# A change to a kernel

A Trainium2 kernel in raw Bass. Each change is traced through the code before it is run; then its result is given, and at the end why.

## The inputs

From the reference program:

~~~python
kernel_name = 'mk_flamingo_gated_d1_seqx_r8_6c934b'
~~~

The reference program's inputs, by name, type and shape:

~~~text
x: float32 [16, 128, 256]
ctx_2048: float32 [16, 128, 256]
mask_Bx1x2048_fk1: float32 [16, 1, 256]
g_xattn: float32 [1]
g_ffn: float32 [1]
L0_xattn_Wq: float32 [128, 128]
L0_xattn_bq: float32 [128]
L0_xattn_Wk: float32 [128, 128]
L0_xattn_bk: float32 [128]
L0_xattn_Wv: float32 [128, 128]
L0_xattn_bv: float32 [128]
L0_ffn_W_gate: float32 [16, 256]
L0_ffn_W_qkv: float32 [768, 256]
~~~

## The kernel

This version passes the check below. Parts that the changes do not touch are left out, as marked.

~~~python
from contextlib import ExitStack
import concourse.bass as bass
from concourse import mybir
F32 = mybir.dt.float32
BF16 = mybir.dt.bfloat16
ALU = mybir.AluOpType
ACT = mybir.ActivationFunctionType
AX = mybir.AxisListType
P = 128
LEVELS = 3
BANK = 512
EPS = 1e-5
NEG = 1000000.0
PAIRS = [(0, 0), (1, 0), (2, 0), (0, 1), (1, 1), (0, 2)]
Q_RUNS = [(0, 0, 3), (3, 0, 2), (5, 0, 1)]
K_RUNS = [(0, 0, 3), (3, 1, 2), (5, 2, 1)]
MAX_ROW = 96
ROWS = MAX_ROW + LEVELS
HALF = 64
RING = 4
LAG = 11
V_RING = 5
DMA = 16
class Batch:
    def __init__(self, c):
        self.c = c
    def __add__(self, n):
        return Batch(self.c + n)
    def times(self, f, extra=0):
        return f * self.c + extra
    def uses(self, f, extra=0, ring=2):
        return f * (self.c // ring) + extra
    @property
    def index(self):
        return self.c
    def slot(self, ring=2):
        return self.c % ring
def reached(eng, semaphore, b, per_batch, extra=0):
    if b.times(per_batch, extra) > 0:
        eng.wait_ge(semaphore, b.times(per_batch, extra))
class Chain:
    def __init__(self, eng, sem):
        self.eng, self.sem, self.n = eng, sem, 0
    def mark(self, instruction):
        instruction.then_inc(self.sem, 1)
        self.n += 1
        return self.n
    def passed(self, mark):
        self.eng.wait_ge(self.sem, mark)
    def __call__(self, instruction):
        self.passed(self.mark(instruction))
def flamingo_kernel(nc, x, ctx_in, mask, g_xattn, g_ffn, Wq, bq, Wk, bk, Wv, bv, W_gate, W_qkv, out):
    B, T, C = x.shape
    H = W_gate.shape[0]
    DX = T // H
    DF = C // H
    PT = C // P
    GROUPS = 4
    HP = H // 2
    NP = len(PAIRS)
    MAX_X = NP * (DX + 1)
    ROWS_X = MAX_X + LEVELS
    assert T == P and C == PT * P and ROWS_X <= HALF and NP * DF == MAX_ROW
    assert P // GROUPS >= 2 * DX + 2 and H == GROUPS * GROUPS
    XATTN_SCALE = float(DX) ** -0.5
    FFN_SCALE = float(DF) ** -0.5
    pairs = nc.dram_tensor("pairs", (B, 2, NP, DX, 2, HP, C), BF16).ap()
    aug_pairs = nc.dram_tensor("aug_pairs", (B, 2, NP, C), BF16).ap()
    qf_levels = nc.dram_tensor("qf_levels", (B, LEVELS, DF, H, T), BF16).ap()
    with ExitStack() as stack:
        def sb(name, shape, dt=F32):
            return stack.enter_context(nc.sbuf_tensor(name, shape, dt))
        def sem(name):
            return stack.enter_context(nc.semaphore(name))
        psum = stack.enter_context(nc.psum_tensor("psum", [P, 8, BANK], F32))
        BANK_PV, BANK_A, BANK_B, BANK_C = 4, 5, 6, 7
        bank_max = [0, BANK_A, BANK_B]
        BANK_D = 1
# ... lines 79 to 101 left out
        aug_r = sb("aug_r", [B, 2, C])
        aug_levels = sb("aug_levels", [B, 2, LEVELS, C], BF16)
        wfT = sb("wfT", [P, PT, 3 * C])
        wgT = sb("wgT", [P, PT, H])
# ... lines 106 to 114 left out
        qk_rest = sb("qk_rest", [P, 2, C])
        qk_levels = sb("qk_levels", [P, 2, 2, LEVELS, C], BF16)
        v_sum = sb("v_sum", [P, PT, P])
        v_cols = sb("v_cols", [P, V_RING, PT, H, 32])
        stacks = sb("stacks", [P, RING, 2, HP, C], BF16)
        qf_stack = sb("qf_stack", [ROWS, RING, H, T], BF16)
        one_rows = sb("one_rows", [LEVELS, HP * C], BF16)
        neg_max = sb("neg_max", [P, 2, 2, HP * PT])
        max_rest = sb("max_rest", [P, 2, HP * PT])
        max_levels = sb("max_levels", [P, 2, LEVELS, HP * PT], BF16)
        max_rows = sb("max_rows", [LEVELS * H * PT, P], BF16)
        probs = sb("probs", [P, 2, GROUPS, PT * C])
        pv_out = sb("pv_out", [P, 2 * C])
        recip = sb("recip", [P, 32])
        recip_g = sb("recip_g", [P, 32])
        attn_t = sb("attn_t", [P, PT, P])
        stats_f = sb("stats_f", [P, 6])
        meanvar_f = sb("meanvar_f", [P, 2])
        rstd_f = sb("rstd_f", [P, 2])
        xn_f = sb("xn_f", [P, C])
        xnT = sb("xnT", [P, PT, T])
        qf_f = sb("qf_f", [P, PT * T])
        qf_rest = sb("qf_rest", [P, PT * T])
        qf_lev = sb("qf_lev", [P, LEVELS, PT * T], BF16)
        logit = sb("logit", [P, H])
        top_neg = sb("top_neg", [P, 2])
        gate_e = sb("gate_e", [P, H])
        gate_sum = sb("gate_sum", [P, 2])
        rank = sb("rank", [P, H])
        rank_top = sb("rank_top", [P, 1])
        chosen = sb("chosen", [P, H])
        kv_sel = sb("kv_sel", [P, 2, H, DF])
        kv_one = sb("kv_one", [P, 2, DF])
        kf_rest = sb("kf_rest", [P, 2, DF])
        kf_rows = sb("kf_rows", [P, ROWS], BF16)
        vf_cols = sb("vf_cols", [P, RING, P // GROUPS])
        kf_stack = sb("kf_stack", [ROWS, RING, T], BF16)
        neg_max_f = sb("neg_max_f", [P, H])
        maxf_rest = sb("maxf_rest", [P, H])
        maxf_levels = sb("maxf_levels", [P, LEVELS * H], BF16)
        maxf_rows = sb("maxf_rows", [LEVELS * H, P], BF16)
        probs_f = sb("probs_f", [P, 2, H * T])
        pvf_out = sb("pvf_out", [P, BANK])
        recip_f = sb("recip_f", [P, H])
        recip_fg = sb("recip_fg", [P, H])
        y_f = sb("y_f", [P, C])
        S = {}
        for name in (
            "weights_in x_first x_second x_rest bias_in gates_in bv_in maskrow_in mask_in qkv_in "
            "const_ready pool_chain dve_chain fill_ready ones_in causal_ready w_transposed w_copied "
            "wf_transposed wf_copied "
            "bias_ordered bias_mm bias_copied tanh_done aug_ready maskT_mm maskcol_ready aug_written vcols_zero vcols_ready "
            "norm_stats rstd_ready xn_ready qk_mm v_mm qk_copied v_added qk_masked qk_high qk_resid qk_mid qk_low v_ready "
            "scores_max max_taken max_split maxT_mm maxT_copied scores_exp exp_done pv_done pv_copied "
            "outT_mm attn_normed attnT_mm x_updated "
            "f_stats f_rstd f_xn f_xnT_mm f_xnT f_kv_mm f_gq_mm f_logit f_gate_e f_selected f_q_copied f_q_high f_q_resid f_q_mid "
            "f_q_low f_kT_in f_kT_mm f_kT f_scores_max f_max_taken f_max_split f_maxT_mm f_maxT_copied f_scores_exp "
            "f_exp_done f_masked f_pv_done f_pv_copied f_outT_mm f_y_ready f_out_ready"
        ).split():
            S[name] = sem(name)
        in_loaded = [sem(f"in_loaded{i}") for i in range(RING)]
        levels_out = [sem(f"levels_out{i}") for i in range(2)]
        stack_in = [sem(f"stack_in{i}") for i in range(2)]
        max_in = [sem(f"max_in{i}") for i in range(2)]
        f_levels_out = [sem(f"f_levels_out{i}") for i in range(2)]
        f_stack_in = [sem(f"f_stack_in{i}") for i in range(2)]
        f_max_in = [sem(f"f_max_in{i}") for i in range(2)]
        out_written = sem("out_written")
        MAX_COLS = LEVELS * HP * PT
        LEVEL_DMAS = len(Q_RUNS) + len(K_RUNS)
        STACK_DMAS = 2 + 4
        def schedule(cross_step, causal_step):
            for s in range(-3, B + 2):
                cross_step(Batch(s))
            for s in range(1, B + 1):
                causal_step(Batch(s))
        def entering(s):
            if s.c == -1:
                return [(Batch(2), -6), (Batch(3), 0)]
            b = s + (3 if s.c < -1 else 4)
            return [(b, 0)] if live(b) else []
        JOIN = B + 1
        JOIN_HEAD = 11
        def joins(s, h, place):
            return s.c - JOIN >= -3 and h == (place if s.c - JOIN > -3 or place < JOIN_HEAD else H - 1)
        def moments_due(s):
            if s.c >= 0:
                return [s + 4] if live(s + 4) else []
            return {-3: [Batch(0), Batch(1)], -2: [Batch(2)], -1: [Batch(3)]}.get(s.c, [])
        def live(b):
            return 0 <= b.c < B
        def lagged(s, n, lag, per_batch):
            return (s + -1, n - lag + per_batch) if n < lag else (s, n - lag)
        block = stack.enter_context(nc.Block())
        @block.sync
        def _(sp):
            def load_x(first, last, signal):
                sp.dma_start(xs[:, first:last, :], x[first:last].rearrange("b t c -> t b c")).then_inc(signal, DMA)
            load_x(0, 2, S["x_first"])
            for n, w in enumerate((Wq, Wk, Wv)):
                sp.dma_start(w_rows[:, n, :], w).then_inc(S["weights_in"], DMA)
            for n, v in enumerate((bq, bk)):
                sp.dma_start(bias_rows[:, n, :], v.rearrange("(a n) -> a n", a=1)).then_inc(S["bias_in"], DMA)
            sp.dma_start(ctx[:, 0, :], ctx_in[0]).then_inc(in_loaded[0], DMA)
            sp.dma_start(mask_all[:, 0, :], mask[0].to_broadcast([P, C])).then_inc(in_loaded[0], DMA)
            sp.dma_start(mask_b[:, :], mask.rearrange("b a c -> (b a) c")).then_inc(S["mask_in"], DMA)
            sp.dma_start(bv_all[:, :], bv.rearrange("(a n) -> a n", a=1).to_broadcast([P, P])).then_inc(S["bv_in"], DMA)
            sp.dma_start(mask_rows[:, :], mask.rearrange("b a (t p) -> (b a t) p", p=P)).then_inc(S["maskrow_in"], DMA)
            for n, v in enumerate((g_xattn, g_ffn)):
                sp.dma_start(gates_in[:, n:n + 1], v.rearrange("(a n) -> a n", a=1).to_broadcast([P, 1]))\
                    .then_inc(S["gates_in"], DMA)
            sp.dma_start(ctx[:, 1, :], ctx_in[1]).then_inc(in_loaded[1], DMA)
            sp.dma_start(mask_all[:, 1, :], mask[1].to_broadcast([P, C])).then_inc(in_loaded[1], DMA)
            load_x(2, 4, S["x_second"])
            sp.wait_ge(S["fill_ready"], 1)
            for par in range(2):
                sp.dma_start(stacks[par * HALF + MAX_X:par * HALF + ROWS_X, :, 1, :, :],
                             one_rows[:, :].unsqueeze(1).to_broadcast([LEVELS, RING, HP * C])).then_inc(S["ones_in"], DMA)
            sp.wait_ge(S["aug_ready"], 1)
            for pair, level, n in Q_RUNS:
                sp.dma_start(aug_pairs[:, 0, pair:pair + n], aug_levels[:, 0, level:level + n]).then_inc(S["aug_written"], DMA)
            for pair, level, n in K_RUNS:
                sp.dma_start(aug_pairs[:, 1, pair:pair + n], aug_levels[:, 1, level:level + 1].to_broadcast([B, n, C]))\
                    .then_inc(S["aug_written"], DMA)
            def load_inputs(b):
                if not live(b):
                    return
                reached(sp, S["v_mm"], b, 1, 1 - RING)
                reached(sp, S["qk_masked"], b, 1, 1 - RING)
                sp.dma_start(ctx[:, b.slot(RING), :], ctx_in[b.index]).then_inc(in_loaded[b.slot(RING)], DMA)
                sp.dma_start(mask_all[:, b.slot(RING), :], mask[b.index].to_broadcast([P, C]))\
                    .then_inc(in_loaded[b.slot(RING)], DMA)
            def write_levels(b):
                if not live(b):
                    return
                sp.wait_ge(S["qk_low"], b.times(1, 1))
                for pair, level, n in Q_RUNS:
                    sp.dma_start(pairs[b.index][0, pair:pair + n].rearrange("n d r h c -> (d r h) n c"),
                                 qk_levels[:, b.slot(), 0, level:level + n, :]).then_inc(levels_out[b.slot()], DMA)
                for pair, level, n in K_RUNS:
                    sp.dma_start(pairs[b.index][1, pair:pair + n].rearrange("n d r h c -> (d r h) n c"),
                                 qk_levels[:, b.slot(), 1, level:level + 1, :].to_broadcast([P, n, C]))\
                        .then_inc(levels_out[b.slot()], DMA)
            def load_stack(b):
                if not live(b):
                    return
                sp.wait_ge(levels_out[b.slot()], b.uses(LEVEL_DMAS * DMA, LEVEL_DMAS * DMA))
                if b.c == 0:
                    sp.wait_ge(S["aug_written"], 2 * LEVELS * DMA)
                for par in range(2):
                    first = par * HALF
                    sp.dma_start(stacks[first:first + NP * DX, b.slot(RING)].rearrange("p s h c -> p s (h c)"),
                                 pairs[b.index][:, :, :, par].rearrange("s n d h c -> (n d) s (h c)"))\
                        .then_inc(stack_in[b.slot()], DMA)
                    first += NP * DX
                    for side in range(2):
                        sp.dma_start(stacks[first:first + NP, b.slot(RING), side],
                                     aug_pairs[b.index][side].unsqueeze(1).to_broadcast([NP, HP, C]))\
                            .then_inc(stack_in[b.slot()], DMA)
            def load_max(b):
                if not live(b):
                    return
                sp.wait_ge(S["maxT_copied"], b.times(1, 1))
                for par in range(2):
                    first = par * HALF + MAX_X
                    sp.dma_start(stacks[first:first + LEVELS, b.slot(RING), 0],
                                 max_rows[par * MAX_COLS:(par + 1) * MAX_COLS, :])\
                        .then_inc(max_in[b.slot()], DMA)
            def cross_step(s):
                load_max(s)
                if s.c < 0:
                    write_levels(s + 3)
                    load_stack(s + 3)
                elif s.c > 0:
                    load_stack(s + 2)
                if s.c >= 0:
                    write_levels(s + 3)
                load_inputs(s + 5)
                if s.c == -2:
                    load_x(4, B, S["x_rest"])
                if s.c == -1:
                    sp.dma_start(wqkv_rows[:, :, :], W_qkv.rearrange("(n p) c -> p n c", p=P)).then_inc(S["qkv_in"], DMA)
                    sp.dma_start(wgate_rows[:, :], W_gate).then_inc(S["qkv_in"], DMA)
                if joins(s, 0, 0):
                    causal_step(Batch(s.c - JOIN))
            def write_f_levels(b):
                if not live(b):
                    return
                sp.wait_ge(S["f_q_low"], b.times(1, 1))
                for t in range(PT):
                    n = DF // PT
                    sp.dma_start(qf_levels[b.index][:, t * n:(t + 1) * n].rearrange("l d h c -> (d h) l c"),
                                 qf_lev[:, :, t * T:(t + 1) * T]).then_inc(f_levels_out[b.slot()], DMA)
            def load_f_stack(b):
                if not live(b):
                    return
                sp.wait_ge(f_levels_out[b.slot()], b.uses(PT * DMA, PT * DMA))
                for pair, level, n in Q_RUNS:
                    sp.dma_start(qf_stack[pair * DF:(pair + n) * DF, b.slot(RING), :, :],
                                 qf_levels[b.index][level:level + n].rearrange("l d h c -> (l d) h c"))\
                        .then_inc(f_stack_in[b.slot()], DMA)
            def load_f_max(b):
                if not live(b):
                    return
                sp.wait_ge(S["f_maxT_copied"], b.times(1, 1))
                sp.dma_start(qf_stack[MAX_ROW:ROWS, b.slot(RING), :, :], maxf_rows[:, :])\
                    .then_inc(f_max_in[b.slot()], DMA)
            def store(b):
                if not live(b):
                    return
                sp.wait_ge(S["f_out_ready"], b.times(1, 1))
                sp.dma_start(out[b.index], xs[:, b.index, :]).then_inc(out_written, DMA)
            def causal_step(s):
                load_f_stack(s + 2)
                load_f_max(s + 1)
                write_f_levels(s + 3)
                store(s + -1)
            schedule(cross_step, causal_step)
            for i in range(2):
                sp.wait_ge(levels_out[i], B // 2 * LEVEL_DMAS * DMA)
                sp.wait_ge(f_levels_out[i], B // 2 * PT * DMA)
            sp.wait_ge(S["aug_written"], 2 * LEVELS * DMA)
            sp.wait_ge(out_written, B * DMA)
        @block.gpsimd
        def _(pool):
            chain = Chain(pool, S["pool_chain"])
# ... lines 341 to 347 left out
            def inverse_std(r, ready, signal, b):
                pool.wait_ge(ready, b.times(1, 1))
                nc.gpsimd.tensor_tensor(r[:, 1:2], r[:, 0:1], half_power[:, :], ALU.pow).then_inc(signal, 1)
            def fill_values():
                chain(nc.gpsimd.memset(v_cols[:, V_RING // 2:V_RING], 0.0))
                pool.wait_ge(S["vcols_zero"], 1)
                for n in range(V_RING):
                    for slot in range(2):
                        view = v_cols[:, n, :, :, :].rearrange("p t (r s j) x -> p (t r) s j x", s=2, j=GROUPS)
                        last = nc.gpsimd.memset(view[:, :, slot, :, 2 * DX + slot:2 * DX + slot + 1], 1.0)
                        last.then_inc(S["vcols_ready"], 1)
                pool.wait_ge(S["vcols_ready"], 2 * V_RING)
            def fill_causal():
                chain(nc.gpsimd.memset(causal_bf[:, :], 0.0))
                chain(nc.gpsimd.affine_select(out=causal_bf[:, :], in_=causal_bf[:, :], compare_op=ALU.is_ge, fill=-1e30,
                                              base=0, pattern=[[-1, P]], channel_multiplier=1))
                chain(nc.gpsimd.memset(vf_cols[:, :, :], 0.0))
                chain(nc.gpsimd.memset(vf_cols[:, :, DF:DF + 1], 1.0))
                for h in range(H):
                    nc.gpsimd.memset(first_head[:, h:h + 1], float(H - h))
                nc.gpsimd.memset(kf_rows[:, :], 1.0).then_inc(S["causal_ready"], 1)
            def cross_step(s):
                for b in moments_due(s):
                    inverse_std(rstd[:, b.slot(), :], S["norm_stats"], S["rstd_ready"], b)
                if s.c == -3:
                    fill_values()
                if s.c == -1:
                    fill_causal()
                for new, _ in entering(s):
                    levels = qk_levels[:, new.slot()]
                    pool.wait_ge(S["qk_copied"], new.times(2, 2))
                    pool.wait_ge(in_loaded[new.slot(RING)], new.uses(2 * DMA, 2 * DMA, RING))
                    nc.gpsimd.tensor_tensor(qk_f[:, :, :], qk_raw[:, :, :],
                                            mask_all[:, new.slot(RING), :].unsqueeze(1).to_broadcast([P, 2, C]),
                                            ALU.mult).then_inc(S["qk_masked"], 1)
                    pool.wait_ge(S["qk_high"], new.times(2, 2))
                    nc.gpsimd.tensor_tensor(qk_rest[:, :, :], qk_f[:, :, :], levels[:, :, 0, :], ALU.subtract)\
                        .then_inc(S["qk_resid"], 1)
                    pool.wait_ge(S["v_added"], new.times(1, 1))
                    if new.c == 0:
                        pool.wait_ge(S["maskcol_ready"], 1)
                    reached(pool, S["pv_done"], new, 4, 4 - 4 * V_RING)
                    for t in range(PT):
                        for slot in range(2):
                            dst = v_cols[:, new.slot(V_RING), t, :, :].rearrange("p (r s j) x -> p r s j x", s=2, j=GROUPS)
                            src = v_sum[:, t, :].rearrange("p (r s j d) -> p r s j d", s=2, j=GROUPS, d=DX)
                            col = mask_col[:, bass.ds(new.times(PT, t), 1)]
                            last = nc.gpsimd.tensor_tensor(
                                dst[:, :, slot, :, slot * DX:(slot + 1) * DX], src[:, :, slot, :, :],
                                col.unsqueeze(2).unsqueeze(3).to_broadcast([P, 2, GROUPS, DX]), ALU.mult)
                    last.then_inc(S["v_ready"], 1)
                    pool.wait_ge(S["qk_mid"], new.times(2, 2))
                    nc.gpsimd.tensor_tensor(levels[:, :, 2, :], qk_rest[:, :, :], levels[:, :, 1, :], ALU.subtract)\
                        .then_inc(S["qk_low"], 1)
                if joins(s, 0, 0):
                    causal_step(Batch(s.c - JOIN))
            def causal_step(s):
                before, new = s + -1, s + 3
                def mask_probs(b, n):
                    pool.wait_ge(S["f_exp_done"], b.times(4, n + 1))
                    part = probs_f[:, b.slot(), n * BANK:(n + 1) * BANK]
                    nc.gpsimd.affine_select(out=part, in_=part, compare_op=ALU.is_ge, fill=0.0, base=0,
                                            pattern=[[0, GROUPS], [1, T]], channel_multiplier=-1)\
                        .then_inc(S["f_masked"], 1)
                if live(new):
                    inverse_std(rstd_f, S["f_stats"], S["f_rstd"], new)
                if live(s):
                    for n in range(4):
                        mask_probs(s, n)
                if live(new):
                    pool.wait_ge(S["f_q_high"], new.times(1, 1))
                    nc.gpsimd.tensor_tensor(qf_rest[:, :], qf_f[:, :], qf_lev[:, 0, :], ALU.subtract)\
                        .then_inc(S["f_q_resid"], 1)
                    pool.wait_ge(S["f_q_mid"], new.times(1, 1))
                    nc.gpsimd.tensor_tensor(qf_lev[:, 2, :], qf_rest[:, :], qf_lev[:, 1, :], ALU.subtract)\
                        .then_inc(S["f_q_low"], 1)
                if live(before):
                    pool.wait_ge(S["f_y_ready"], before.times(1, 1))
                    nc.gpsimd.tensor_tensor(xs[:, before.index, :], y_f[:, :], xs[:, before.index, :], ALU.add)\
                        .then_inc(S["f_out_ready"], 1)
            schedule(cross_step, causal_step)
        @block.tensor
        def _(pe):
            mm = nc.tensor.matmul
            pe.wait_ge(S["weights_in"], 3 * DMA)
            pe.wait_ge(S["const_ready"], 2)
            for n in range(3):
                last = nc.tensor.transpose(psum[:, BANK_A, n * P:(n + 1) * P], w_rows[:, n, :], ident[:, :])
            last.then_inc(S["w_transposed"], 1)
            pe.wait_ge(S["bias_ordered"], 2)
            for n in range(2):
                last = mm(psum[:, BANK_B, n:n + 1], bias_perm[0:1, n, :], ones_row[0:1, 0:1], start=True, stop=True)
            last.then_inc(S["bias_mm"], 1)
            pe.wait_ge(S["w_copied"], 3)
            def turn_mask():
                pe.wait_ge(S["maskrow_in"], DMA)
                nc.tensor.transpose(psum[:, bank_max[0], 0:B * PT], mask_rows[:, :], ident[0:B * PT, 0:B * PT])\
                    .then_inc(S["maskT_mm"], 1)
            def project_qk(b, turned):
                pe.wait_ge(S["xn_ready"], b.times(1, 1))
                pe.wait_ge(in_loaded[b.slot(RING)], b.uses(2 * DMA, 2 * DMA, RING))
                if turned:
                    pe.wait_ge(S["maxT_copied"], turned.times(1, 1))
                reached(pe, S["v_added"], b, 1)
                mm(psum[:, BANK_C, 0:C], wT[:, 0, :], xn[:, :], start=True, stop=True)
                mm(psum[:, BANK_C, C:2 * C], wT[:, 1, :], ctx[:, b.slot(RING), :], start=True, stop=True)\
                    .then_inc(S["qk_mm"], 1)
            def project_v(b):
                pe.wait_ge(S["qk_copied"], b.times(2, 2))
                for t in range(PT):
                    last = mm(psum[:, BANK_C, t * P:(t + 1) * P], ctx[:, b.slot(RING), t * P:(t + 1) * P], wT[:, 2, :],
                              start=True, stop=True)
                last.then_inc(S["v_mm"], 1)
            def max_free(b, h):
                if h == 0:
                    pe.wait_ge(stack_in[b.slot()], b.uses(STACK_DMAS * DMA, STACK_DMAS * DMA))
                reached(pe, S["max_taken"], b, H, h + 1 - len(bank_max))
            def max_scores(b, h, t):
                first = h % 2 * HALF
                last = mm(psum[:, bank_max[b.times(H, h) % len(bank_max)], t * C:(t + 1) * C],
                          stacks[first:first + MAX_X, b.slot(RING), 0, h // 2, t * P:(t + 1) * P],
                          stacks[first:first + MAX_X, b.slot(RING), 1, h // 2, :], start=True, stop=True)
                if t == PT - 1:
                    last.then_inc(S["scores_max"], 1)
            def turn_max(b):
                pe.wait_ge(S["max_split"], b.times(1, 1))
                pe.wait_ge(S["v_added"], min(b.c + 4, B))
                if b.c == B - 1:
                    pe.wait_ge(S["f_q_copied"], 1)
                nc.tensor.transpose(psum[0:LEVELS * H * PT, BANK_C, 0:P // 2].bitcast(BF16),
                                    max_levels[:, :, :, :].rearrange("p r l x -> p (r l x)"),
                                    ident_bf[:, :]).then_inc(S["maxT_mm"], 1)
            def exp_free(b, h):
                if h == 0:
                    if b.c == 0:
                        pe.wait_ge(S["ones_in"], 2 * DMA)
                    pe.wait_ge(max_in[b.slot()], b.uses(2 * DMA, 2 * DMA))
                reached(pe, S["exp_done"], b, H, h - 1)
            def exp_scores(b, h, t):
                first = h % 2 * HALF
                last = mm(psum[:, bank_exp[h % 2], t * C:(t + 1) * C],
                          stacks[first:first + ROWS_X, b.slot(RING), 1, h // 2, t * P:(t + 1) * P],
                          stacks[first:first + ROWS_X, b.slot(RING), 0, h // 2, :], start=True, stop=True)
                if t == PT - 1:
                    last.then_inc(S["scores_exp"], 1)
            def value_product(b, quad, t):
                region = quad // 2
                if t == 0:
                    pe.wait_ge(S["exp_done"], b.times(H, GROUPS * (quad + 1)))
                    if quad == 0:
                        pe.wait_ge(S["v_ready"], b.times(1, 1))
                        reached(pe, S["pv_copied"], b, 1)
                for j in range(GROUPS):
                    last = mm(psum[j * 32:(j + 1) * 32, BANK_PV, region * C:(region + 1) * C],
                              v_cols[:, b.slot(V_RING), t, GROUPS * quad + j, :],
                              probs[:, quad % 2, j, t * C:(t + 1) * C],
                              start=(quad % 2 == 0 and t == 0), stop=(quad % 2 == 1 and t == PT - 1),
                              skip_group_check=True)
                if t == PT - 1:
                    last.then_inc(S["pv_done"], 1)
            def turn_outputs(b):
                reached(pe, S["x_updated"], b, 1)
                if b.c == B - 1:
                    pe.wait_ge(S["f_maxT_copied"], 1)
                pe.wait_ge(S["pv_copied"], b.times(1, 1))
                for t in range(PT):
                    for r in range(2):
                        n = t * 2 + r
                        last = nc.tensor.transpose(psum[:, BANK_D, n * P:(n + 1) * P],
                                                   pv_out[:, r * C + t * P:r * C + (t + 1) * P], ident[:, :])
                last.then_inc(S["outT_mm"], 1)
            def turn_back(b):
                pe.wait_ge(S["attn_normed"], b.times(1, 1))
                for t in range(PT):
                    last = nc.tensor.transpose(psum[:, BANK_D, t * P:(t + 1) * P], attn_t[:, t, :], ident[:, :])
                last.then_inc(S["attnT_mm"], 1)
            def turn_ffn_weights():
                pe.wait_ge(S["qkv_in"], 2 * DMA)
                for part, bank in enumerate((bank_exp[0], bank_exp[1], BANK_PV)):
                    for c in range(PT):
                        for t in range(PT):
                            last = nc.tensor.transpose(psum[:, bank, c * C + t * P:c * C + (t + 1) * P],
                                                       wqkv_rows[:, part * PT + t, c * P:(c + 1) * P], ident[:, :])
                for c in range(PT):
                    last = nc.tensor.transpose(psum[:, BANK_C, c * H:(c + 1) * H],
                                               wgate_rows[:, c * P:(c + 1) * P], ident[0:H, 0:H])
                last.then_inc(S["wf_transposed"], 1)
            def cross_step(s):
                out_b, nxt = s + -2, s + 1
                if s.c == -1:
                    pe.wait_ge(S["maskcol_ready"], 1)
                for h in range(H):
                    b, e = lagged(s, h, LAG, H)
                    quad, j = divmod(e, GROUPS)
                    if live(nxt):
                        max_free(nxt, h)
                    if live(b):
                        exp_free(b, e)
                    for t in range(PT):
                        if live(nxt):
                            max_scores(nxt, h, t)
                        if live(b):
                            exp_scores(b, e, t)
                    if j % 2:
                        b, q = (b + -1, GROUPS - 1) if quad == 0 else (b, quad - 1)
                        if live(b):
                            value_product(b, q, j // 2)
                    if h == 3 and live(s):
                        turn_max(s)
                    if h == 4 and s.c == 0:
                        pe.wait_ge(S["maxT_copied"], 1)
                        turn_ffn_weights()
                    for new, off in entering(s):
                        if h == 6 + off:
                            if s.c == 0:
                                pe.wait_ge(S["wf_copied"], 5)
                            project_qk(new, s if live(s) else None)
                        if h == 9 + off:
                            project_v(new)
                    if h == 7 and s.c == -3:
                        turn_mask()
                    if h == 0 and live(out_b):
                        turn_outputs(out_b)
                    if h == 6 and live(out_b):
                        turn_back(out_b)
                    if joins(s, h, JOIN_HEAD):
                        causal_step(Batch(s.c - JOIN))
            def f_turn_x(b):
                pe.wait_ge(S["f_xn"], b.times(1, 1))
                for c in range(PT):
                    last = nc.tensor.transpose(psum[:, BANK_B, c * T:(c + 1) * T], xn_f[:, c * P:(c + 1) * P], ident[:, :])
                last.then_inc(S["f_xnT_mm"], 1)
            def f_project_kv(b):
                reached(pe, S["f_selected"], b, 1)
                for c in range(PT):
                    last = mm(psum[:, BANK_A, :], xnT[:, c, :], wfT[:, c, C:3 * C], start=(c == 0), stop=(c == PT - 1))
                last.then_inc(S["f_kv_mm"], 1)
            def f_project_gq(b):
                pe.wait_ge(S["f_xnT"], b.times(1, 1))
                if b.c < 2:
                    pe.wait_ge(S["maxT_copied"], B - 1 + b.c)
                for c in range(PT):
                    mm(psum[:, BANK_C, PT * T:PT * T + H], xnT[:, c, :], wgT[:, c, :], start=(c == 0), stop=(c == PT - 1))
# ... lines 591 to 595 left out
            def f_turn_k(b):
                pe.wait_ge(S["f_kT_in"], b.times(1, 1))
                nc.tensor.transpose(psum[0:ROWS, bank_max_f[0], 0:T // 2].bitcast(BF16), kf_rows[:, :],
                                    ident_bf[:, :]).then_inc(S["f_kT_mm"], 1)
            def f_max_scores(b, n):
                if n == 0:
                    pe.wait_ge(S["f_kT"], b.times(1, 1))
                    pe.wait_ge(f_stack_in[b.slot()], b.uses(len(Q_RUNS) * DMA, len(Q_RUNS) * DMA))
                if n == 1:
                    reached(pe, S["f_maxT_copied"], b, 1)
                    if b.c < 2:
                        pe.wait_ge(S["x_updated"], B - 1 + b.c)
                reached(pe, S["f_max_taken"], b, 4, n - 1)
                bank = bank_max_f[n % 2]
                mm(psum[:, bank, :].rearrange("p (h t) -> p h t", h=GROUPS), ident_bf[:, :],
# ... lines 611 to 618 left out
            def f_turn_max(b):
                pe.wait_ge(S["f_max_split"], b.times(1, 1))
                nc.tensor.transpose(psum[0:LEVELS * H, bank_max_f[1], 0:P // 2].bitcast(BF16), maxf_levels[:, :],
                                    ident_bf[:, :]).then_inc(S["f_maxT_mm"], 1)
            def f_exp_scores(b, n):
                if n == 0:
                    pe.wait_ge(f_max_in[b.slot()], b.uses(DMA, DMA))
                reached(pe, S["f_exp_done"], b, 4, n - 1)
                mm(psum[:, bank_exp[n % 2], :], kf_stack[:, b.slot(RING), :],
                   qf_stack[:, b.slot(RING), GROUPS * n:GROUPS * (n + 1), :], start=True, stop=True)\
                    .then_inc(S["f_scores_exp"], 1)
            def f_value_product(b):
                pe.wait_ge(S["f_masked"], b.times(4, 4))
                for n in range(GROUPS):
                    last = mm(psum[32 * n:32 * (n + 1), BANK_PV, :], vf_cols[:, b.slot(RING), :],
                              probs_f[:, b.slot(), n * BANK:(n + 1) * BANK], start=True, stop=True)
                last.then_inc(S["f_pv_done"], 1)
            def f_turn_outputs(b):
                pe.wait_ge(S["f_pv_copied"], b.times(1, 1))
                for j in range(GROUPS):
                    last = nc.tensor.transpose(psum[:, BANK_B, j * P:(j + 1) * P], pvf_out[:, j * T:(j + 1) * T],
                                               ident[:, :])
                last.then_inc(S["f_outT_mm"], 1)
            def causal_step(s):
                before, nxt, nxt2, new = s + -1, s + 1, s + 2, s + 3
                if s.c == -3:
                    pe.wait_ge(S["causal_ready"], 1)
                    pe.wait_ge(S["max_taken"], H * B)
                for n in range(4):
                    if live(s):
                        f_exp_scores(s, n)
                    if live(nxt):
                        f_max_scores(nxt, n)
                    if n == 2 and live(new):
                        f_turn_x(new)
                if live(new):
                    f_project_gq(new)
                if live(before):
                    if not live(new):
                        reached(pe, S["f_y_ready"], before, 1)
                    f_turn_outputs(before)
                if live(nxt):
                    f_turn_max(nxt)
                if live(s):
                    f_value_product(s)
                if live(new):
                    f_project_kv(new)
                if live(nxt2):
                    f_turn_k(nxt2)
            schedule(cross_step, causal_step)
        @block.scalar
        def _(act):
            def copy(dst, src, bias=0.0, scale=1.0, function=ACT.Copy):
                return nc.scalar.activation(dst, src, function, bias=bias, scale=scale)
            act.wait_ge(S["bias_in"], 2 * DMA)
            for n, scale in enumerate((XATTN_SCALE, 1.0)):
                copy(bias_perm[:, n, :].rearrange("a (d r h) -> a d r h", r=2, h=HP),
                     bias_rows[:, n, :].rearrange("a (h r d) -> a d r h", r=2, d=DX), scale=scale).then_inc(S["bias_ordered"], 1)
            act.wait_ge(S["bias_mm"], 1)
            for n in range(2):
                copy(bias_col[:, n:n + 1], psum[:, BANK_B, n:n + 1]).then_inc(S["bias_copied"], 1)
            def cross_step(s):
                before = s + -1
                def copy_max(b):
                    act.wait_ge(S["maxT_mm"], b.times(1, 1))
                    if b.c >= 1:
                        last = b + -1
                        act.wait_ge(max_in[last.slot()], last.uses(2 * DMA, 2 * DMA))
                    copy(max_rows[:, :], psum[0:LEVELS * H * PT, BANK_C, 0:P // 2].bitcast(BF16))\
                        .then_inc(S["maxT_copied"], 1)
                for h in range(H):
                    b, e = lagged(s, h, LAG, H)
                    quad, j = divmod(e, GROUPS)
                    if live(b):
                        act.wait_ge(S["scores_exp"], b.times(H, e + 1))
                        if j == 0:
                            reached(act, S["pv_done"], b, 4, quad - 1)
                        nc.scalar.activation(probs[:, quad % 2, j, :], psum[:, bank_exp[e % 2], :], ACT.Exp)\
                            .then_inc(S["exp_done"], 1)
                    if h == 3 and live(s):
                        copy_max(s)
                    if h == 15 and live(before):
                        act.wait_ge(S["pv_done"], before.times(4, 4))
                        copy(pv_out[:, :], psum[:, BANK_PV, :]).then_inc(S["pv_copied"], 1)
                    if h == 4 and s.c == 0:
                        act.wait_ge(S["wf_transposed"], 1)
                        for c in range(PT):
                            copy(wfT[:, c, 0:C].rearrange("p (d h) -> p h d", h=H),
                                 psum[:, bank_exp[0], c * C:(c + 1) * C].rearrange("p (h d) -> p h d", h=H),
                                 scale=FFN_SCALE).then_inc(S["wf_copied"], 1)
                        for n, bank in enumerate((bank_exp[1], BANK_PV)):
                            copy(wfT[:, :, (n + 1) * C:(n + 2) * C],
                                 psum[:, bank, :].rearrange("p (c o) -> p c o", c=PT)).then_inc(S["wf_copied"], 1)
                        copy(wgT[:, :, :], psum[:, BANK_C, 0:PT * H].rearrange("p (c h) -> p c h", c=PT))\
                            .then_inc(S["wf_copied"], 1)
                    for new, off in entering(s):
                        n = h - 6 - off
                        if n in (0, 1):
                            if n == 0:
                                act.wait_ge(S["qk_mm"], new.times(1, 1))
                                if new.c == 0:
                                    act.wait_ge(S["bias_copied"], 2)
                            copy(qk_raw[:, n, :], psum[:, BANK_C, n * C:(n + 1) * C], bias=bias_col[:, n:n + 1],
                                 function=ACT.Identity).then_inc(S["qk_copied"], 1)
                        n = h - 10 - off
                        if n in (0, 1):
                            if n == 0:
                                if new.c >= 2:
                                    last = new + -2
                                    act.wait_ge(levels_out[last.slot()], last.uses(LEVEL_DMAS * DMA, LEVEL_DMAS * DMA))
                                act.wait_ge(S["qk_masked"], new.times(1, 1))
                            copy(qk_levels[:, new.slot(), n, 0, :], qk_f[:, n, :]).then_inc(S["qk_high"], 1)
                        n = h - 13 - off
                        if n in (0, 1):
                            if n == 0:
                                act.wait_ge(S["qk_resid"], new.times(1, 1))
                            copy(qk_levels[:, new.slot(), n, 1, :], qk_rest[:, n, :]).then_inc(S["qk_mid"], 1)
                    if h == 7 and s.c == -3:
                        act.wait_ge(S["maskT_mm"], 1)
                        copy(mask_col[:, :], psum[:, bank_max[0], 0:B * PT]).then_inc(S["maskcol_ready"], 1)
                        act.wait_ge(S["gates_in"], 2 * DMA)
                        nc.scalar.activation(gates[:, :], gates_in[:, :], ACT.Tanh).then_inc(S["tanh_done"], 1)
                    if joins(s, h, JOIN_HEAD):
                        causal_step(Batch(s.c - JOIN))
            def causal_step(s):
                before, nxt, nxt2, new = s + -1, s + 1, s + 2, s + 3
                if live(nxt2):
                    act.wait_ge(S["f_logit"], nxt2.times(1, 1))
                    nc.scalar.activation(gate_e[:, :], logit[:, :], ACT.Exp, bias=top_neg[:, 0:1],
                                         accum_out=gate_sum[:, 0:1]).then_inc(S["f_gate_e"], 1)
                for n in range(4):
                    if n == 2 and live(new):
                        act.wait_ge(S["f_xnT_mm"], new.times(1, 1))
                        copy(xnT[:, :, :], psum[:, BANK_B, 0:PT * T].rearrange("p (c t) -> p c t", c=PT))\
                            .then_inc(S["f_xnT"], 1)
                    if live(s):
                        act.wait_ge(S["f_scores_exp"], s.times(4, n + 1))
                        nc.scalar.activation(probs_f[:, s.slot(), n * BANK:(n + 1) * BANK], psum[:, bank_exp[n % 2], :],
                                             ACT.Exp).then_inc(S["f_exp_done"], 1)
                if live(new):
                    act.wait_ge(S["f_gq_mm"], new.times(1, 1))
                    reached(act, S["f_q_low"], new, 1)
                    copy(logit[:, :], psum[:, BANK_C, PT * T:PT * T + H])
                    copy(qf_f[:, :], psum[:, BANK_C, 0:PT * T]).then_inc(S["f_q_copied"], 1)
                    act.wait_ge(S["f_q_copied"], new.times(1, 1))
                    if new.c >= 1:
                        last = new + -1
                        act.wait_ge(f_levels_out[last.slot()], last.uses(PT * DMA, PT * DMA))
                    copy(qf_lev[:, 0, :], qf_f[:, :]).then_inc(S["f_q_high"], 1)
                if live(nxt):
                    act.wait_ge(S["f_maxT_mm"], nxt.times(1, 1))
                    if nxt.c >= 1:
                        last = nxt + -1
                        act.wait_ge(f_max_in[last.slot()], last.uses(DMA, DMA))
                    copy(maxf_rows[:, :], psum[0:LEVELS * H, bank_max_f[1], 0:P // 2].bitcast(BF16))\
                        .then_inc(S["f_maxT_copied"], 1)
                if live(s):
                    act.wait_ge(S["f_pv_done"], s.times(1, 1))
                    copy(pvf_out[:, :], psum[:, BANK_PV, :]).then_inc(S["f_pv_copied"], 1)
                if live(new):
                    act.wait_ge(S["f_q_resid"], new.times(1, 1))
                    copy(qf_lev[:, 1, :], qf_rest[:, :]).then_inc(S["f_q_mid"], 1)
                if live(nxt2):
                    act.wait_ge(S["f_kT_mm"], nxt2.times(1, 1))
                    copy(kf_stack[:, nxt2.slot(RING), :], psum[0:ROWS, bank_max_f[0], 0:T // 2].bitcast(BF16))\
                        .then_inc(S["f_kT"], 1)
            schedule(cross_step, causal_step)
        @block.vector
        def _(dve):
# ... lines 788 to 790 left out
            def copy_weights():
                dve.wait_ge(S["w_transposed"], 1)
                v.tensor_scalar(wT[:, 0, :].rearrange("p (d r h) -> p h r d", r=2, h=HP),
                                psum[:, BANK_A, 0:P].rearrange("p (h r d) -> p h r d", r=2, h=HP),
                                XATTN_SCALE, None, ALU.mult).then_inc(S["w_copied"], 1)
                v.tensor_copy(wT[:, 1, :].rearrange("p (d r h) -> p h r d", r=2, h=HP),
                              psum[:, BANK_A, P:2 * P].rearrange("p (h r d) -> p h r d", r=2, h=HP)).then_inc(S["w_copied"], 1)
                v.tensor_copy(wT[:, 2, :], psum[:, BANK_A, 2 * P:3 * P]).then_inc(S["w_copied"], 1)
            def split_mask():
                dve.wait_ge(S["mask_in"], DMA)
                v.tensor_copy(aug_f[:, 0, :], mask_b[:, :])
                chain(v.tensor_scalar(aug_f[:, 1, :], mask_b[:, :], 1.0, NEG, ALU.subtract, ALU.mult))
                chain(v.tensor_copy(aug_levels[:, :, 0, :], aug_f[:, :, :]))
                chain(v.tensor_tensor(aug_r[:, :, :], aug_f[:, :, :], aug_levels[:, :, 0, :], ALU.subtract))
                chain(v.tensor_copy(aug_levels[:, :, 1, :], aug_r[:, :, :]))
                v.tensor_tensor(aug_levels[:, :, 2, :], aug_r[:, :, :], aug_levels[:, :, 1, :], ALU.subtract)\
                    .then_inc(S["aug_ready"], 1)
            def split_max(part, neg, levels, rest, signal, mark):
                if mark is not None:
                    chain.passed(mark)
                if part == 0:
                    return chain.mark(v.tensor_copy(levels[0], neg))
                if part == 1:
                    return chain.mark(v.tensor_tensor(rest, neg, levels[0], ALU.subtract))
                if part == 2:
                    return chain.mark(v.tensor_copy(levels[1], rest))
                v.tensor_tensor(levels[2], rest, levels[1], ALU.subtract).then_inc(signal, 1)
            def moments(part, b, st, mv, r, signal, mark=None):
                if part == 0:
                    return chain.mark(v.bn_stats(st, xs[:, b.index, :]))
                if part == 1:
                    chain.passed(mark)
                    return chain.mark(v.bn_aggr(mv, st))
                chain.passed(mark)
                v.tensor_scalar(r[:, 0:1], mv[:, 1:2], EPS, None, ALU.add).then_inc(signal, 1)
            def normalise(b, dst, mv, r, signal):
                v.tensor_scalar(dst[:, :], xs[:, b.index, :], mv[:, 0:1], r[:, 1:2], ALU.subtract, ALU.mult)\
                    .then_inc(signal, 1)
# ... lines 829 to 846 left out
            def cross_step(s):
                out_b, nxt = s + -2, s + 1
                split = stat = norm = None
                def split_part(part, mark):
                    return split_max(part, neg_max[:, s.slot()], [max_levels[:, :, l, :] for l in range(LEVELS)],
                                     max_rest[:, :, :], S["max_split"], mark)
                def moments_part(part, b, mark=None):
                    i = b.slot()
                    return moments(part, b, stats[:, i, :], meanvar[:, i, :], rstd[:, i, :], S["norm_stats"], mark)
# ... lines 856 to 872 left out
                for h in range(H):
# ... lines 874 to 892 left out
                    for new, off in entering(s):
                        if h == max(0, 3 + off):
                            dve.wait_ge(S["rstd_ready"], new.times(1, 1))
                            reached(dve, S["qk_mm"], new, 1)
                            normalise(new, xn, meanvar[:, new.slot(), :], rstd[:, new.slot(), :], S["xn_ready"])
                        if h == 10 + off:
                            if new.c == 0:
                                dve.wait_ge(S["bv_in"], DMA)
                            dve.wait_ge(S["v_mm"], new.times(1, 1))
                            reached(dve, S["v_ready"], new, 1)
                            v.tensor_tensor(v_sum[:, :, :],
                                            psum[:, BANK_C, 0:PT * P].rearrange("p (t o) -> p t o", t=PT),
# ... lines 905 to 921 left out
            def choose_head(part, mark=None):
                if mark is not None:
                    chain.passed(mark)
                if part == 0:
                    return chain.mark(v.tensor_scalar(rank[:, :], logit[:, :], top_neg[:, 0:1], 0.0, ALU.add, ALU.is_ge))
                if part == 1:
                    return chain.mark(v.tensor_tensor(rank[:, :], rank[:, :], first_head[:, :], ALU.mult))
                if part == 2:
                    return chain.mark(v.tensor_reduce(out=rank_top[:, :], in_=rank[:, :], op=ALU.max, axis=AX.X))
                return chain.mark(v.tensor_scalar(chosen[:, :], rank[:, :], rank_top[:, 0:1], None, ALU.is_ge))
# ... lines 932 to 943 left out
            def finish(part, b, mark=None):
# ... lines 945 to 951 left out
                if part == 2:
                    if b.c + 4 >= B:
                        reached(dve, S["f_out_ready"], b, 1)
                    chain.passed(mark)
                    v.tensor_tensor(y_f[:, :].rearrange("p (g j d) -> p j g d", g=GROUPS, j=GROUPS), rows[:, :, :, 0:DF],
                                    recip_fg[:, :].rearrange("p (j g) -> p j g", j=GROUPS).unsqueeze(3)
                                    .to_broadcast([P, GROUPS, GROUPS, DF]), ALU.mult).then_inc(S["f_y_ready"], 1)
            def causal_step(s):
                before, nxt, nxt2, new = s + -1, s + 1, s + 2, s + 3
                stat = split = kv = gate = head = norm = None
                def reduce_max(n):
                    if live(nxt):
                        dve.wait_ge(S["f_scores_max"], nxt.times(4, n + 1))
                        v.tensor_reduce(out=neg_max_f[:, n * GROUPS:(n + 1) * GROUPS],
                                        in_=psum[:, bank_max_f[n % 2], :]
                                        .rearrange("p (h t) -> p h t", h=GROUPS), op=ALU.max, axis=AX.X, negate=True)\
                            .then_inc(S["f_max_taken"], 1)
                def split_part(part, mark=None):
                    if live(nxt):
                        return split_max(part, neg_max_f[:, :], [maxf_levels[:, l * H:(l + 1) * H] for l in range(LEVELS)],
                                         maxf_rest[:, :], S["f_max_split"], mark)
                def moments_part(part, mark=None):
                    if live(new):
                        return moments(part, new, stats_f[:, :], meanvar_f[:, :], rstd_f[:, :], S["f_stats"], mark)
                def choose_part(part, mark=None):
                    if live(nxt2):
                        return choose_head(part, mark)
                def lay_out_part(part, mark):
                    if live(nxt2):
                        return lay_out_k(part, mark)
                def finish_part(part, mark=None):
                    if live(before):
                        return finish(part, before, mark)
# ... lines 985 to 1037 left out
_INS = ['x', 'ctx_2048', 'mask_Bx1x2048_fk1', 'g_xattn', 'g_ffn', 'L0_xattn_Wq', 'L0_xattn_bq', 'L0_xattn_Wk',
        'L0_xattn_bk', 'L0_xattn_Wv', 'L0_xattn_bv', 'L0_ffn_W_gate', 'L0_ffn_W_qkv']
def kernel(**inputs):
# ... lines 1041 to 1046 left out
    for name in _INS:
        a = _np.ascontiguousarray(inputs[name])
        arrays[f"in_{name}"] = a
        args.append(nc.dram_tensor(f"in_{name}", a.shape, _mybir.dt.from_np(a.dtype), kind="ExternalInput").ap())
    x = inputs["x"]
    out = nc.dram_tensor("out", x.shape, _mybir.dt.float32, kind="ExternalOutput").ap()
# ... lines 1053 to 1056 left out
~~~

## The check

Each version is built for the chip and then run in the instruction-level simulator with its race detector on. The run must end, and the outputs must be finite and agree with the reference within bounds. A version can fail by a data race, a semaphore race, a deadlock, NaN or inf, wrong values, a read of memory that it has not written, or a refusal by the build. The simulator fills memory that was never written with NaN and refuses most reads of bytes that still belong to an earlier tile.

## Change 1, to the kernel above

~~~diff
--- before.py
+++ after.py
@@ -271,17 +271,7 @@
                         sp.dma_start(stacks[first:first + NP, b.slot(RING), side],
                                      aug_pairs[b.index][side].unsqueeze(1).to_broadcast([NP, HP, C]))\
                             .then_inc(stack_in[b.slot()], DMA)
-            def load_max(b):
-                if not live(b):
-                    return
-                sp.wait_ge(S["maxT_copied"], b.times(1, 1))
-                for par in range(2):
-                    first = par * HALF + MAX_X
-                    sp.dma_start(stacks[first:first + LEVELS, b.slot(RING), 0],
-                                 max_rows[par * MAX_COLS:(par + 1) * MAX_COLS, :])\
-                        .then_inc(max_in[b.slot()], DMA)
             def cross_step(s):
-                load_max(s)
                 if s.c < 0:
                     write_levels(s + 3)
                     load_stack(s + 3)
@@ -686,6 +676,12 @@
                         act.wait_ge(max_in[last.slot()], last.uses(2 * DMA, 2 * DMA))
                     copy(max_rows[:, :], psum[0:LEVELS * H * PT, BANK_C, 0:P // 2].bitcast(BF16))\
                         .then_inc(S["maxT_copied"], 1)
+                    act.wait_ge(S["maxT_copied"], b.times(1, 1))
+                    for par in range(2):
+                        first = par * HALF + MAX_X
+                        act.dma_start(stacks[first:first + LEVELS, b.slot(RING), 0],
+                                      max_rows[par * MAX_COLS:(par + 1) * MAX_COLS, :])\
+                            .then_inc(max_in[b.slot()], DMA)
                 for h in range(H):
                     b, e = lagged(s, h, LAG, H)
                     quad, j = divmod(e, GROUPS)
~~~

### Trace

1. The diff makes three edits.
   - Sync engine: `load_max` is removed, and with it `sp.wait_ge(S["maxT_copied"], b.times(1, 1))` and two DMAs into `stacks[..., slot, 0]`, rows 54..56 of each half.
   - Sync `cross_step`: the leading call `load_max(s)` is gone.
   - Scalar `copy_max`: a wait on `maxT_copied` ≥ b+1 is added, followed by the same two DMAs on the scalar queue, incrementing `max_in[b.slot()]`.

2. The new DMAs come first. Two things are checked: the read of `max_rows`, and legality. The copy increments `maxT_copied` to b+1, and `act.wait_ge(S["maxT_copied"], b.times(1, 1))` then holds the queue until that copy has finished. For b=0 the value is 1, for b=3 it is 4, and for b=B-1 it is B. Only `copy_max` increments this semaphore. The Trainium skill (DMA: Bandwidth & Descriptors) lets plain DMAs issue from the ACT queue as HWDGE, and SBUF to SBUF is not PSUM traffic. Slices of `max_rows` (96 rows, split 48/48) and target shapes are unchanged. This read is ordered behind its writer.

3. Could the scalar engine wait on itself for ever? The copy precedes its own wait in program order and depends on `maxT_mm`. The next `copy_max` waits on `max_in[last.slot()]`, with increments now issued one step earlier on the same queue. For b=1, `max_in[0]` must reach 32, and batch 0's two DMAs give 2×16. For b=2, `max_in[1]` must reach 32 from batch 1. For b=3, `max_in[0]` must reach 64 from batches 0 and 2. No cycle appears.

4. Is `max_in` still unambiguous? Batches b and b+2 share one semaphore. Batch b+2's DMAs are issued after the scalar wait on batch b+1's. Before batch b+1's DMAs, `copy_max(b+1)` waited for batch b's full count. The counts of one parity therefore never mix, and the tensor wait `max_in >= b.uses(32, 32)` keeps its meaning.

5. Does the new DMA overwrite `stacks` rows 54..56 while the tensor engine still reads slot b%4 for batch b-4? At `copy_max(b)`, step b, h=3, the scalar engine has already passed `scores_exp` for batch b-1, e=8 (h=3 gives e=3-11+16=8). Every exp matmul of b-4 completed long before that. `max_scores` reads only `first:first + MAX_X`, rows 0..53. The scalar engine's own `scores_exp` waits order the move.

6. Next is the removed wait. On the sync queue it stood ahead of these calls in `cross_step(s)`: `load_stack(s + 2)` for s>0, `write_levels(s + 3)` and `load_inputs(s + 5)`. Each needs a check of what it relied on.

7. `load_inputs` carries its own guards, `v_mm` and `qk_masked` at b+1-4, covering both readers of the four-slot ring visible here. `write_levels` waits on `qk_low` and writes a separate DRAM region per batch, so no old reader exists.

8. `load_stack(b)` waits only on `levels_out[b.slot()]`, plus `aug_written` for batch 0. It writes `stacks` slot b%4: rows 0..47 of each half for both sides, then rows 48..53. With RING=4, batches 0 to 3 use fresh slots: `load_stack(0)`, `(1)`, `(2)` at s=-3, -2, -1 and `load_stack(3)` at s=1. The first reuse is `load_stack(4)` at s=2, into slot 0. `load_x(4, B, ...)` indicates that batch 4 exists.

9. Who last reads slot 0 for batch 0? `exp_scores(0, e, t)` reads `stacks[first:first + ROWS_X, 0, 1, ...]` and side 0, rows 0..56. By `lagged(s, h, 11, 16)`, e=0..4 are issued at step 0, h=11..15, and e=5..15 at step 1, h=0..10. The stack must not be overwritten before the last of these completes.

10. In the version before, `load_max(2)` at s=2 waited for `maxT_copied` ≥ 3. The scalar engine reaches that copy at step 2, h=3, after its step-1 waits on `scores_exp` up to batch 0, e=15. This wait therefore ordered all of batch 0's exp reads before `load_stack(4)`.

11. Does `levels_out[0]` now order it instead? For b=4 the value is 96·2+96 = 288, supplied by batches 0, 2 and 4 (6 DMAs each). Batch 4's DMAs come from `write_levels(4)` at s=1, which waits for `qk_low` ≥ 5. Batch 4 enters at step 0 (`entering(0)` gives s+4). The gpsimd engine issues that `qk_low` after `qk_mid` ≥ 10, which the scalar engine posts at step 0, h=13 and 14. At h=14 the scalar engine has handled batch 0 only up to e=3. Among the other inputs to `qk_low` are `v_added` at step 0, h=10, `qk_masked` and `qk_resid`; the `pv_done` guard for batch 4 is 16+4-20=0, hence no wait. Nothing printed in this chain follows `exp_scores(0, 5..15)`.

12. Could another earlier sync wait supply the order? Before `load_stack(4)` the queue holds, from s=0 and s=1: `load_inputs(5)` and `load_inputs(6)`, with `v_mm` and `qk_masked` at 2 and 3 (batches 1 and 2, entered before step 0); `write_levels(3)`; `load_stack(3)`, on batch 3's levels; and `write_levels(4)`. None touches `exp_done`, `scores_exp`, `pv_done` or a later `maxT_copied`. Some vector `cross_step` lines are left out, but the printed `v_added` site sits at step 0, and the `qk_mid` site in the printed scalar code precedes exps e=4 and up, so the closing order is not there.

13. The same hole recurs in a middle trip: at s=3, `load_stack(5)` goes to slot 1 while `exp_scores(1, ...)` may still run in steps 1 and 2. At the end, `load_stack(B-1)` at s=B-3 faces batch B-5 in the same way.

14. The sync queue is now free to start `load_stack(4)` while the tensor engine still reads slot 0 for batch 0 during step 1. The DMA write and the matmul read of the same SBUF bytes have no wait between them. Wrong scores could follow, but the unordered pair itself is met first by the race detector and exists on every schedule. No deadlock, semaphore fault or build refusal was found. The forecast is a data race on `stacks`.

Verdict before the run: it fails with a data race (chance of passing: 4 in 100).

### Result

The version failed with a semaphore race.

~~~text
SemaphoreRace: SP (I-144) increments semaphore 194:stack_in1 from 96 to 112 and is not ordered after PE (I-1178)'s wait for it >= 96, which can be met by SP (I-104) (incremented it to 32), SP (I-105) (incremented it to 48), SP (I-106) (incremented it to 64), SP (I-107) (incremented it to 80), SP (I-108) (incremented it to 96) and also by SP (I-105) (incremented it to 48), SP (I-106) (incremented it to 64), SP (I-107) (incremented it to 80), SP (I-108) (incremented it to 96) and this update: on hardware the wait may pass after either.
~~~

## Trying a fix

`load_stack` issues `STACK_DMAS` = 6 DMAs of 16, so batch 1 brings `stack_in[1]` to 96, the count that `max_free(1, 0)` awaits at tensor step 0. SP I-144 is the first DMA of `load_stack(3)`, raising it to 112 at s=1. Batch 3 entered at step -1, so its `levels_out` wait does not follow the tensor wait; fresh stack bytes (step 8) do not protect the shared semaphore. Removing SP's `maxT_copied` wait set this off: `load_max(1)` needed 2, and that copy follows `turn_max(1)` and all `max_scores(1)`. A repair can put an equivalent wait before `load_stack(s + 2)`. Restoring it at the head of SP's `cross_step`, for every live s, also closes the stack reuse in steps 8 to 13; the DMAs stay on the scalar queue.

~~~diff
--- before.py
+++ after.py
@@ -273,4 +273,6 @@
                             .then_inc(stack_in[b.slot()], DMA)
             def cross_step(s):
+                if live(s):
+                    sp.wait_ge(S["maxT_copied"], s.times(1, 1))
                 if s.c < 0:
                     write_levels(s + 3)
~~~

At s=1 the wait for `maxT_copied` >= 2 orders `load_stack(3)` after the tensor wait on `stack_in[1]`. At s=2 the wait for 3 follows the last exp read of batch 0, so slot 0 may be refilled. SP waits where it did before the change, and the scalar copy needs nothing later from SP, so no cycle is expected. The remaining risk is an ordering formerly passed through SP's `max_in` increments in a left-out line; it looks small. Chance of passing: 92 in 100.

The patched version passed the check.

The patched version passes, so the restored wait, with the DMAs left on the scalar queue, clears the reported semaphore race; it was not run on a chip. It cures the fault, since the tensor wait now precedes `load_stack(3)`. It gives up SP's freedom from the copy: `write_levels` and `load_inputs`, which have their own guards, are held with it. At s=0 no `load_stack` is called, so the wait there is not needed for either fault.

## Why change 1 failed

The deciding rule stands behind the message: an increment that a wait did not count, but that can help to meet it in place of one that it counted, races with it when it is ordered neither after the wait nor after the increments that the wait counted. Here the first increment of `load_stack(3)` was ordered neither after the tensor wait nor after all of batch 1's increments that the wait counted. The Trainium skill's page on DMA gives the reason: with two DMAs in flight on one semaphore, the later one's engine completions can fill the count. Before the change, the leading `load_max(s)` call supplied this order.

The trace in hindsight. Step 4 tested semaphore sharing only for `max_in`, and step 8 looked only at whether the slot of `load_stack(3)` was fresh. The memory slot cycles by four, but `.then_inc(stack_in[b.slot()], DMA)` cycles by two. No step visited that semaphore, and step 14's statement that no semaphore fault was found rested on this. Batch 2's increments of `stack_in0` were ordered after batch 0's wait: its `project_qk` is issued at tensor step -1, h=0, after `max_free(0, 0)`.

The data race on slot 0 by `load_stack(4)` is supported by the printed waits but was not the reported fault. Step 14 was therefore wrong that the race detector meets that pair first. The patched version lacks it: at s=2 SP waits for `maxT_copied` ≥ 3, which follows batch 0's exp matmuls, as step 10 has it.

To carry over. When a wait is moved off a queue that issues DMAs, recheck every later DMA on that queue for both its buffer slot and its semaphore, since the two may cycle with different periods, as `slot(RING)` and `slot()` do here.
